# A change to a kernel

A Trainium2 kernel in raw Bass. Each change is traced through the code before it is run; then its result is given, and at the end why.

## The inputs

The reference program's inputs, by name, type and shape:

~~~text
x: float32 [256, 1024]
src: int32 [8192]
dst: int32 [8192]
L0_gnn_W_hh: float32 [2048, 1024]
L0_gnn_b_hh: float32 [1024]
L0_gnn_W_oo: float32 [2048, 1024]
L0_gnn_b_oo: float32 [1024]
L0_gnn_W_ho: float32 [2048, 1024]
L0_gnn_b_ho: float32 [1024]
L0_gnn_W_a: float32 [1024, 1]
L0_gnn_b_a: float32 [1]
L0_gnn_W_hn: float32 [2048, 1024]
L0_gnn_b_hn: float32 [1024]
L0_gnn_W_on: float32 [2048, 1024]
L0_gnn_b_on: float32 [1024]
L1_gnn_W: float32 [1024, 1024]
L1_gnn_a: float32 [1, 2048]
~~~

## The kernel

This version passes the check below. Parts that the changes do not touch are left out, as marked.

~~~python
from contextlib import ExitStack
import concourse.bass as bass
from concourse import mybir
P = 128
N = 256
D = 1024
E = 8192
NH = 64
E_HH, E_OO = 128, 640
E_ST = E_HH + E_OO
E_HO = E - E_ST
JH = E_HO // P
JS = JH // 2
JO = E_OO // P
# ... lines 15 to 30 stand in the diff
SLOPE, EPS_L1, EPS_LN = 0.1, 1e-5, 1e-5
BIG = 3.0e38
F32 = mybir.dt.float32
F32R = mybir.dt.float32r
# ... lines 35 to 40 left out
def gnn_two_layers(nc, x, src, dst, W_hh, b_hh, W_oo, b_oo, W_ho, b_ho, W_a, b_a, W_hn, b_hn, W_on, b_on,
                   L1_W, L1_a, out):
    ctx = ExitStack()
    with ctx:
        def sb(name, shape, dt=F32, stack=ctx):
            return stack.enter_context(nc.sbuf_tensor(name, shape, dt))
        def sem(name):
            return ctx.enter_context(nc.semaphore(name))
# ... lines 49 to 62 left out
        bias_bc = sb("bias_bc", [P, 2, D], F32, before_hi_45)
        before_hi_45.close()
        hi_45 = sb("hi_45", [P, 2, D], F32R)
        before_hi = ExitStack()
        b_ho_bc = sb("b_ho_bc", [P, D], F32, before_hi)
        before_hi.close()
        hi_3 = sb("hi_3", [P, D], F32R)
        ident = sb("ident", [P, P])
        irow = sb("irow", [P, N + 1])
# ... lines 72 to 76 left out
        st_col = sb("st_col", [P, 2, 1 + JO], I32)
        st_colf = sb("st_colf", [P, 2, 1 + JO])
        keys = sb("keys", [P, NL, 3])
        steer = sb("steer", [1, NL + LAG, 4], I32)
        mixed_key = sb("mixed_key", [P, 2, NM])
        mixed_idx = sb("mixed_idx", [P, 2, NM], I32)
        mixed_logit = sb("mixed_logit", [P, NM])
# ... lines 84 to 99 left out
        oh = sb("oh", [P, 2, 2, 2 * P], F32R)
# ... lines 101 to 117 left out
        S_log = sb("S_log", [P, 3, 2, N])
        S_cnt = sb("S_cnt", [P, 3, 2, N])
        regions = ExitStack()
        before_A = ExitStack()
        tabs = sb("tabs", [P, 2, 2, D], F32, before_A)
# ... lines 123 to 126 left out
        A_tab = sb("A_tab", [P, 4, D], F32R, regions)
# ... lines 128 to 133 left out
        B_tab = sb("B_tab", [P, 4, D], F32R, regions)
        before_halves = ExitStack()
        hh_x = sb("hh_x", [P, 2, KC, P], F32, before_halves)
# ... lines 137 to 155 left out
        tcls_i = sb("tcls_i", [P, 3, NL], I32, sort)
# ... lines 157 to 162 left out
        over = sb("over", [P, NC, JH], F32, ranks)
        more = sb("more", [P, NC, NC], F32, ranks)
        ranks.close()
        tile_val = sb("tile_val", [P, JS, 2, NT], BF16, sort)
# ... lines 167 to 179 stand in the diff
        PT = sb("PT", [P, 2, N], F32, last)
        zT_hi = sb("zT_hi", [P, KC, N], F32R, last)
        zT_lo = sb("zT_lo", [P, KC, N], F32R, last)
        z_both = sb("z_both", [P, KC, 2, 2, Q], F32R, last)
        x1 = sb("x1", [P, 2, D], F32, last)
        h1 = sb("h1", [P, 2, D], F32, last)
        y1 = sb("y1", [P, 2, D], F32, last)
        y2 = sb("y2", [P, 2, D], F32, last)
# ... lines 188 to 198 stand in the diff
        ps = ctx.enter_context(nc.psum_tensor("ps", [P, 4096], F32))
        G0, G1 = ps[:, 0:2048], ps[:, 2048:4096]
        def flat(T, a=0, b=KC):
            return T[:, a:b, :].rearrange("p c n -> p (c n)")
        def row_of(t):
# ... lines 204 to 215 stand in the diff
        indices_in = sem("indices_in")
        x_rows_in = sem("x_rows_in")
        tabs_out = [sem(f"tabs_out{k}") for k in range(2)]
# ... lines 219 to 226 stand in the diff
        mixed_scattered = sem("mixed_scattered")
        eps_made = sem("eps_made")
        ident_made = sem("ident_made")
        st_dist_made = sem("st_dist_made")
# ... lines 231 to 239 left out
        dve_done = sem("dve_done")
        setup_done = sem("setup_done")
        pe_step = sem("pe_step")
        act_step = sem("act_step")
        dve_step = sem("dve_step")
# ... lines 245 to 252 left out
        reduced = sem("reduced")
        ends_made = sem("ends_made")
        scaled = sem("scaled")
        quarter_hi = sem("quarter_hi")
# ... lines 257 to 274 left out
        END = {"ooA": 8, "ooB": 16, "hoA": 30, "hh": 40, "hoB": 48, "hn": 76, "upd": 80, "h1": 88}
        UX = END["hoB"] + 2 * NB + 2
# ... lines 277 to 290 left out
        def halves(n):
# ... lines 292 to 294 left out
            if apart(n):
                return hi_apart[n - END["hoB"] - NB], in_place
            return W_hi[:, ring(n), :], W_lo[:, ring(n), :]
        def lo_count(n, pool):
# ... lines 299 to 309 stand in the diff
            return PE_STAGES.index(s) + 1
        def act_at(s):
            return ACT_STAGES.index(s) + 1
        def dve_at(s):
            return DVE_STAGES.index(s) + 1
        block = ctx.enter_context(nc.Block())
        @block.sync
        def _(sp):
# ... lines 318 to 321 left out
            for n, (name, W, k) in enumerate(stream):
# ... lines 323 to 337 left out
                if n == NS - 1:
                    sp.dma_start(bias_bc[:, 1, :], b_oo.partition_broadcast(P)).then_inc(biases_in, 16)
                    sp.dma_start(wa_bc[:], W_a.rearrange("d o -> (d o)").partition_broadcast(P)).then_inc(consts_in, 16)
                    sp.dma_start(ba_bc[:], b_a.partition_broadcast(P)).then_inc(consts_in, 16)
                    for to, b in ((bias_bc[:, 0, :], b_hh), (b_ho_bc[:], b_ho)):
                        sp.dma_start(to, b.partition_broadcast(P)).then_inc(biases_in, 16)
# ... lines 344 to 346 left out
            sp.dma_start(out[P:N, 0:512], y2[:, 1, 0:512]).then_inc(out_in, 16)
            sp.wait_ge(out_in, 48)
        @block.gpsimd
        def _(pool):
            mine = [0]
            def link(ins):
                mine[0] += 1
                ins.then_inc(pool_done, 1)
                pool.wait_ge(pool_done, mine[0])
            ga = nc.gpsimd
            exact = dict(allow_small_or_imprecise_dtypes=True)
            ga.memset(eps_ln[:], EPS_LN).then_inc(eps_made, 1)
# ... lines 359 to 361 left out
            ga.iota(irow[:], pattern=[[1, N + 1]], base=0, channel_multiplier=0, **exact).then_inc(pool_done, 1)
            ga.memset(gate[:], 1.0).then_inc(pool_done, 1)
            ga.memset(tri[:], 1.0).then_inc(pool_done, 1)
            ga.memset(ones_b[:], 1.0).then_inc(pool_done, 1)
            ga.memset(ones_f[:], 1.0).then_inc(pool_done, 1)
            ga.memset(zero_b[:], 0.0).then_inc(pool_done, 1)
# ... lines 368 to 375 left out
            ga.nop().then_inc(setup_done, 1)
            pool.wait_ge(indices_in, 64)
# ... lines 378 to 380 left out
            def lows(a, b):
                for n in range(a, b):
                    if by_pool(n):
                        pool.wait_ge(hi_made, hi_count(n))
                        hi, lo = halves(n)
                        ga.tensor_tensor(lo, W_raw[:, n // 2 % NS, n % 2, :], hi.bitcast(F32), ALU.subtract) \
                          .then_inc(lo_pool, 1)
# ... lines 388 to 390 left out
            def add_targets(t):
                pool.wait_ge(sources_in[t - 1], 16)
                pool.indirect_dma_start(row_of(t), None, tab_dram[1], bass.IndirectOffsetOnAxis(st_col[:, 1, t:t + 1], 0),
                                        compute_op=ALU.add).then_inc(rows_in[t - 1], 16)
            pool.wait_ge(tabs_out[0], 16)
            for t in range(1, JO + 1):
                fetch_sources(t)
            pool.wait_ge(tabs_out[1], 16)
            for t in range(1, JO + 1):
                add_targets(t)
            def ends(t):
                if t >= U:
                    pool.wait_ge(scattered, 1 + JO + t + 2 - U)
                pair = sc[:, t % U:t % U + 2, 0:2, :]
                link(ga.tensor_tensor(pair, irow[:, 1:Q + 1].unsqueeze(1).unsqueeze(1).broadcast_to([P, 2, 2, Q]),
# ... lines 406 to 425 stand in the diff
            for a, b in ((0, 2), (2, NL)):
                if a:
                    pool.wait_ge(chunk_used, END["hh"])
                pool.dma_start(key_rows[:, :, a * P:b * P],
                               key_dram[:, a:b, :].rearrange("k t m -> k (t m)").partition_broadcast(P)) \
                                   .then_inc(keys_back if a else first_keys_back, 16)
            for q in range(2):
                for i, part in enumerate((xT_hi, xT_lo) if q == 0 else (xT_lo, xT_hi)):
                    ga.tensor_copy(x_both[:, :, q, i, :], part[:, :, q * Q:(q + 1) * Q]).then_inc(both_made, 1)
            pool.wait_ge(dve_step, dve_at("hoA_b"))
            pool.wait_ge(ho_out[0], 16)
            fetch_mixed(0)
            fetch_mixed(1)
# ... lines 439 to 486 stand in the diff
                link(ga.memset(pick_f[r:r + 1, Q:Q + P], 1.0))
            link(ga.memset(shift_f[0:Q, :], 0.0))
            link(ga.tensor_copy(shift_f[0:Q, Q:P], ident[0:Q, 0:Q]))
            ga.nop().then_inc(pick_made, 1)
            pool.wait_ge(biases_in, 112)
            ga.tensor_scalar(bias_bc[:, 1, :], bias_bc[:, 1, :], -1.0, None, ALU.mult).then_inc(less_target, 1)
            pool.wait_ge(pe_step, pe_at("x1T1"))
            ga.tensor_scalar(x1[:], x1[:], -1.0, None, ALU.add).then_inc(x1_less_one, 1)
        @block.scalar
        def _(act):
            sa = nc.scalar
            for k, v in enumerate((src, dst)):
                act.dma_start(edges[:, k, :], v[E_ST:E].rearrange("(p j) -> p j", p=P)).then_inc(edges_in, 16)
            for k, v in enumerate((src, dst)):
                act.dma_start(st_col[:, k, 0:1], v[0:E_HH].rearrange("(p j) -> p j", p=P)).then_inc(indices_in, 16)
                act.dma_start(st_col[:, k, 1:], v[E_HH:E_ST].rearrange("(p j) -> p j", p=P)).then_inc(indices_in, 16)
            act.wait_ge(eps_made, 1)
            sa.copy(warm[:, 0:1], eps_ln[:])
            def high(n):
                if n == 0:
                    act.wait_ge(first_in, 16)
                else:
                    act.wait_ge(w_in[n // 2 % NS], 16 * (n // 2 // NS + 1))
                if len(in_ring(n)) > NB and not apart(n):
                    act.wait_ge(chunk_used, in_ring(n)[-1 - NB] + 1)
                sa.copy(halves(n)[0], W_raw[:, n // 2 % NS, n % 2, :]).then_inc(hi_made, 1)
# ... lines 513 to 515 left out
            def x_high(a, b, name):
                act.wait_ge(pe_step, pe_at(name))
                sa.copy(flat(xT_hi, a, b), G0[:, a * N:b * N]).then_inc(act_step, 1)
            def places(k):
                own = slice(k * Q, (k + 1) * Q)
                sa.copy(place_no[:, own, :], irow[:, own].unsqueeze(2).broadcast_to([P, Q, JS])).then_inc(places_made, 1)
# ... lines 522 to 526 left out
            def static_onehots(k):
                act.wait_ge(st_dist_made, 2 * (1 + JO))
                sa.activation(st_oh[:, k, :, :], st_oh[:, k, :, :], ACT.Relu, bias=1.0, scale=-1.0).then_inc(st_oh_made, 1)
# ... lines 530 to 534 left out
            high(2)
            high(3)
            act.wait_ge(setup_done, 1)
            places(0)
            high(4)
            places(1)
            for n in range(5, 10):
# ... lines 542 to 552 stand in the diff
            high(14)
# ... lines 554 to 559 stand in the diff
                high(n)
            act.wait_ge(chunk_used, END["ooB"])
            sa.copy(tabs[:, 1, :, :].rearrange("p h d -> p (h d)"), G0).then_inc(act_step, 1)
            act.wait_ge(act_step, act_at("ooB_out"))
            act.dma_start(tab_dram[1].rearrange("(h p) d -> p h d", p=P), tabs[:, 1, :, :]).then_inc(tabs_out[1], 16)
            for n in (24, 25, 28, 29):
                high(n)
            def take(T, kind, b):
                sa.copy(T[:, kind, :, :].rearrange("p h n -> p (h n)"), bank(b)).then_inc(act_step, 1)
# ... lines 569 to 578 left out
            act.wait_ge(tabs_out[0], 16)
            act.wait_ge(tabs_out[1], 16)
# ... lines 581 to 583 left out
            act.wait_ge(dve_step, dve_at("hoA_lo"))
            for h in range(2):
                sa.copy(rows[:, h, :], G1[:, h * D:(h + 1) * D]).then_inc(act_step, 1)
            act.wait_ge(act_step, act_at("A_rows1"))
            act.dma_start(ho_dram[0].rearrange("(h p) d -> p h d", p=P), rows[:, 0:2, :]).then_inc(ho_out[0], 16)
# ... lines 589 to 605 left out
            def scale_ends(t):
                act.wait_ge(ends_made, t // 2 + 1)
                act.wait_ge(reduced, t + 1)
                sa.activation(sc[:, t % U, 2, :], sc[:, t % U, 1, :], ACT.Copy, scale=keys[:, t, 2:3]) \
                  .then_inc(scaled, 1)
            act.wait_ge(first_keys_back, 16)
            distance(0)
            onehot(0)
            act.wait_ge(keys_back, 16)
# ... lines 615 to 664 stand in the diff
                act.dma_start(bn_rows[:, k, :], b.partition_broadcast(Q)).then_inc(biases_in, 16)
            act.wait_ge(scattered, 1 + JO + NL)
            for q in range(2):
                ins = sa.copy(S_cnt[q * Q:(q + 1) * Q, 2, :, :],
                              G0[0:Q, 0:D].rearrange("p (h q n) -> p q h n", h=2, n=N)[:, q, :, :])
# ... lines 670 to 674 left out
            sa.copy(bn_parts[:], bn_rows).then_inc(act_step, 1)
            high(UX)
            high(UX + 1)
            act.wait_ge(dve_step, dve_at("maxima"))
# ... lines 679 to 683 left out
            for s in range(2):
                act.wait_ge(pe_step, pe_at(f"zT{s}"))
                sa.copy(flat(zT_hi, 4 * s, 4 * s + 4), G0[:, 0:D]).then_inc(act_step, 1)
                act.wait_ge(act_step, act_at(f"zT{s}"))
# ... lines 688 to 692 left out
            act.wait_ge(chunk_used, UX)
# ... lines 694 to 707 left out
            def x1_high(h, a, b, stage_of):
                act.wait_ge(pe_step, pe_at(stage_of))
                sa.copy(xT_hi[:, a:b, h * P:(h + 1) * P],
                        G0[:, h * D + a * P:h * D + b * P].rearrange("p (c n) -> p c n", n=P)).then_inc(act_step, 1)
            act.wait_ge(chunk_used, END["hn"])
            sa.copy(bn_parts[:, 0, :], G0[Q:P, D:2 * D]).then_inc(act_step, 1)
            high(END["upd"])
            act.wait_ge(pe_step, pe_at("q1"))
            sa.copy(bn_parts[:, 1, :], G1[0:Q, 0:D]).then_inc(act_step, 1)
# ... lines 717 to 733 left out
            def h_copy(h, a, b):
                sa.copy(h1[:, h, a:b], G1[:, h * D + a:h * D + b]).then_inc(act_step, 1)
# ... lines 736 to 743 left out
            act.wait_ge(pe_step, pe_at("albc"))
# ... lines 745 to 748 left out
            def positive(h, a, b):
                sa.activation(y1[:, h, a:b], G1[:, h * D + a:h * D + b], ACT.Relu).then_inc(act_step, 1)
# ... lines 751 to 753 left out
            act.wait_ge(pe_step, pe_at("hp0"))
# ... lines 755 to 757 left out
            for part, (a, b) in ((1, (0, 512)), (2, (512, D))):
                act.wait_ge(pe_step, pe_at(f"hp{part}"))
# ... lines 760 to 771 left out
            act.wait_ge(act_step, act_at("out3"))
            act.dma_start(out[P:N, 512:D], y2[:, 1, 512:D]).then_inc(out_in, 16)
        @block.vector
        def _(dve):
            v = nc.vector
            mine = [0]
            def link(ins):
                mine[0] += 1
                ins.then_inc(dve_done, 1)
                dve.wait_ge(dve_done, mine[0])
            said = [0]
            def stage(name):
                assert DVE_STAGES[said[0]] == name, name
                said[0] += 1
                v.nop().then_inc(dve_step, 1)
            def low(n):
                if not by_pool(n):
                    dve.wait_ge(hi_made, hi_count(n))
                    hi, lo = halves(n)
                    v.tensor_tensor(lo, W_raw[:, n // 2 % NS, n % 2, :], hi.bitcast(F32), ALU.subtract).then_inc(lo_made, 1)
            def lows(a, b):
                for n in range(a, b):
                    low(n)
            def x_low(a, b, name):
                dve.wait_ge(act_step, act_at(name))
# ... lines 797 to 799 left out
            def tiles_of(s):
                cols = slice(s * JS, (s + 1) * JS)
                link(v.tensor_tensor(tile_oh[:], slot_b[:, 0, cols].unsqueeze(2).broadcast_to([P, JS, NT]),
                                     irow[:, 0:NT].unsqueeze(1).broadcast_to([P, JS, NT]), ALU.is_equal))
            def tile_values(s, k):
                cols = slice(s * JS, (s + 1) * JS)
                link(v.tensor_tensor(tile_val[:, :, k, :], tile_oh[:],
                                     val[:, k, cols].unsqueeze(2).broadcast_to([P, JS, NT]), ALU.mult))
            def positions_of(s):
                cols = slice(s * JS, (s + 1) * JS)
                link(v.tensor_tensor(pos_oh[:], slot_b[:, 1, cols].unsqueeze(1).broadcast_to([P, P, JS]),
                                     place_no[:], ALU.is_equal))
                stage(f"placed{s}")
# ... lines 813 to 827 left out
            link(v.tensor_tensor_scan(cum[:].rearrange("p c j -> p (c j)"), gate[:].rearrange("p c j -> p (c j)"),
                                      cls_oh[:].rearrange("p c j -> p (c j)"), 0.0, ALU.mult, ALU.add))
            low(3)
            link(v.tensor_copy(tot[:], cum[:, :, JH - 1]))
            stage("tot")
            low(4)
            dve.wait_ge(pe_step, pe_at("totals"))
# ... lines 835 to 848 stand in the diff
            link(v.tensor_reduce(left, more[:], AX, ALU.add))
            link(v.tensor_reduce(full[:], got, AX, ALU.add))
# ... lines 851 to 856 stand in the diff
            link(v.tensor_tensor(rest_of, allc, got, ALU.subtract))
            link(v.tensor_scalar(rest_of, rest_of, 0.0, None, ALU.max))
            link(v.tensor_tensor_scan(shift_by, cw[:, 7, :], rest_of, float(NL * P), ALU.mult, ALU.add))
# ... lines 860 to 919 stand in the diff
                                            accum_out=st_logit[:, t:t + 1]))
            def hh_logit():
                acc = G0[:, 0:D]
                dve.wait_ge(chunk_used, END["hh"])
                link(v.tensor_tensor(acc, acc, bias_bc[:, 0, :], ALU.add))
                link(v.scalar_tensor_tensor(junk[:], acc, 0.0, wa_bc[:], ALU.max, ALU.mult,
# ... lines 926 to 961 left out
            def low_quarter(tab, acc, before, a, b, f=0, width=D):
                for i, q in enumerate(range(a, b)):
                    r = (q % 2) * Q
                    dve.wait_ge(quarter_hi, before + i + 1)
                    link(v.tensor_tensor(tab[Q:P, q, f:f + width], acc[r:r + Q, (q // 2) * D + f:(q // 2) * D + f + width],
                                         tab[0:Q, q, f:f + width].bitcast(F32), ALU.subtract))
            dve.wait_ge(pe_step, pe_at("perm1"))
            placed = bank(2)[:, 0:2 * NT].rearrange("p (k t) -> p k t", k=2)
            link(v.tensor_tensor(key_col[:], placed[:, :, 0:NL], tile_q[:], ALU.subtract))
            link(v.tensor_copy(keys[:, :, 0:2], key_col[:].rearrange("p k t -> p t k")))
# ... lines 972 to 977 stand in the diff
            low(28)
            low(29)
            dve.wait_ge(act_step, act_at("C_hh"))
# ... lines 981 to 993 left out
            dve.wait_ge(act_step, act_at("C_oo"))
# ... lines 995 to 1004 left out
            lows(END["hh"] + NB, END["hoB"])
            for kind, sums in ((1, "L_oo"), (0, "L_hh")):
                dve.wait_ge(act_step, act_at(sums))
                static_means(kind)
# ... lines 1009 to 1016 stand in the diff
            def reduce_tile(t):
                acc = tile_sums(t)
                dve.wait_ge(gathered, t + 1)
# ... lines 1020 to 1039 stand in the diff
            link(v.tensor_tensor(small[:, 2:4], small[:, 2:4], small[:, 44:46], ALU.max))
            link(v.tensor_scalar(small[:, 0:2], small[:, 2:4], -1.0, None, ALU.mult))
            stage("maxima")
            low(UX - 2)
            for h in range(2):
                dve.wait_ge(act_step, act_at(f"soft{h}"))
# ... lines 1046 to 1056 left out
            dve.wait_ge(pe_step, pe_at("PT"))
# ... lines 1058 to 1060 left out
            for s in range(2):
                dve.wait_ge(act_step, act_at(f"zT{s}"))
# ... lines 1063 to 1067 left out
                dve.wait_ge(act_step, act_at(f"both{s}"))
# ... lines 1069 to 1083 left out
            def inverse(a, b, name):
                dve.wait_ge(act_step, act_at(name))
# ... lines 1086 to 1088 left out
            def x1_low(h, a, b, name):
                dve.wait_ge(act_step, act_at(name))
# ... lines 1091 to 1095 left out
            dve.wait_ge(pe_step, pe_at("shift0"))
            residual(G0[:, D:2 * D], slice(0, Q), 0)
            low(END["upd"])
            dve.wait_ge(pe_step, pe_at("shift1"))
# ... lines 1100 to 1126 left out
            dve.wait_ge(pe_step, pe_at("h_0"))
# ... lines 1128 to 1132 left out
            dve.wait_ge(pe_step, pe_at("h_1"))
# ... lines 1134 to 1145 left out
            for h in range(2):
                dve.wait_ge(act_step, act_at(f"exp{h}"))
# ... lines 1148 to 1150 left out
            dve.wait_ge(pe_step, pe_at("sums"))
# ... lines 1152 to 1155 left out
            def elu_and_add(h, a, b, exp, relu, total):
                own = slice(a, b)
                dve.wait_ge(act_step, act_at(exp))
                link(v.scalar_tensor_tensor(y2[:, h, own], y2[:, h, own], 1.0, x1[:, h, own], ALU.min, ALU.add))
                dve.wait_ge(act_step, act_at(relu))
# ... lines 1161 to 1178 left out
        def _(pe):
            mm = nc.tensor.matmul
            said = [0]
            def stage(ins, name):
                assert PE_STAGES[said[0]] == name, name
                said[0] += 1
                ins.then_inc(pe_step, 1)
# ... lines 1186 to 1229 left out
            def hh_dense(a, b):
                for n in range(a, b):
                    row = chunks[n][1]
# ... lines 1233 to 1266 left out
            pe.wait_ge(dve_step, dve_at("xT0a"))
            x_dense(0, 2, G1, 0, END["ooA"])
            pe.wait_ge(dve_step, dve_at("xT0b"))
# ... lines 1270 to 1283 left out
            pe.wait_ge(act_step, act_at("hh_x"))
            x_dense(END["ooA"], END["ooB"], G0)
            pe.wait_ge(dve_step, dve_at("ooA_out"))
            hoA_dense(16, 18)
            pe.wait_ge(act_step, act_at("ooB_out"))
# ... lines 1289 to 1305 left out
            pe.wait_ge(dve_step, dve_at("hoA_lo"))
            pe.wait_ge(act_step, act_at("A_rows1"))
            hoB = (G1, END["hh"], END["hoB"])
            x_dense(END["hh"], END["hh"] + 1, *hoB)
            pe.wait_ge(act_step, act_at("C_hh"))
# ... lines 1311 to 1320 left out
            pe.wait_ge(act_step, act_at("L_hh"))
            open_bank(0)
            open_bank(1)
            def load(t):
                return nc.values_load_multi_w_load_instructions(
                    steer[0:1, t, :], engines=(mybir.EngineType.PE,), min_val=0, max_val=3 * D,
# ... lines 1327 to 1354 stand in the diff
                ins = mm(G0[:, bass.ds(column.with_bounds(min_val=0, max_val=15 * Q), Q)],
                         sc[:, t % U, 1:3, :].rearrange("p r n -> p (r n)"), sc[:, t % U, 0, :],
                         start=False, stop=False, skip_group_check=True)
                ins.then_inc(scattered, 1)
            for _ in range(5):
                mm(bank(2), xT_hi[:, 0, 0:P], flat(xT_hi, 0, 2), start=True, stop=True, skip_group_check=True)
            for t in range(NL):
                of_source, of_target, column, _ = load(t)
# ... lines 1363 to 1370 stand in the diff
                pe.wait_ge(act_step, act_at(f"q{q}_low"))
                for f in range(0, D, 512):
                    ins = mm(ps[:, (2 + 2 * q) * 512 + f:(3 + 2 * q) * 512 + f], shift[0:Q, (1 - q) * Q:(1 - q) * Q + P],
                             bn_parts[:, q, f:f + 512], start=False, stop=False, skip_group_check=True)
                stage(ins, f"shift{q}")
            def update(a, b, parts=(0, 1)):
                for n in range(a, b):
# ... lines 1378 to 1381 left out
                    if n == END["hoB"] + 2:
                        pe.wait_ge(reduced, NL)
                    q = 0 if name == "hn" else 1
                    acc = ps[:, (2 + 2 * q) * 512:(4 + 2 * q) * 512]
# ... lines 1386 to 1392 left out
                    if q == 1 and 1 in parts:
                        for part, Ws in ((hi, (W1, W0)), (lo, (W1,))):
                            for f in range(0, D, 512):
                                for W in Ws:
                                    ins = mm(G1[:, D + f:D + f + 512], part[:, c, P:N], W[:, f:f + 512],
                                             start=first and part is hi and W is W1, stop=final and part is lo)
                            if parts == (1,) and n == END["hn"] and part is hi:
                                add_lows(1)
# ... lines 1401 to 1408 stand in the diff
            update(END["hoB"] + 2, UX - 1)
            pe.wait_ge(dve_step, dve_at("P"))
            for hs in range(2):
                for hd in range(2):
                    ins = nc.tensor.transpose(bank(0)[:, hs * N + hd * P:hs * N + (hd + 1) * P],
                                              S_log[:, 0, hd, hs * P:(hs + 1) * P], ident[:])
            stage(ins, "PT")
            update(UX - 1, UX)
            pe.wait_ge(dve_step, dve_at("PT"))
            for s in range(2):
                if s == 1:
                    pe.wait_ge(dve_step, dve_at("zT0"))
# ... lines 1421 to 1427 left out
                if s == 1:
                    pe.wait_ge(dve_step, dve_at("parts"))
                    for acc, k, columns in ((G0[:, D:2 * D], 0, slice(P, 2 * P)), (G1[:, 0:D], 1, slice(0, P)),
                                            (G1[:, D:2 * D], 1, slice(Q, Q + P))):
                        for f in range(0, D, 512):
                            mm(acc[:, f:f + 512], pick[:, columns], bn_parts[:, k, f:f + 512], start=False, stop=False,
                               skip_group_check=True)
            update(UX + 6, 70)
            pe.wait_ge(dve_step, dve_at("zT1"))
# ... lines 1437 to 1486 left out
            for hd in range(2):
# ... lines 1488 to 1493 left out
                for n in range(2):
                    if hd and n:
                        pe.wait_ge(act_step, act_at("h1_1"))
# ... lines 1497 to 1519 left out
~~~

## The check

Each version is built for the chip and then run in the instruction-level simulator with its race detector on. The run must end, and the outputs must be finite and agree with the reference within bounds. A version can fail by a data race, a semaphore race, a deadlock, NaN or inf, wrong values, a read of memory that it has not written, or a refusal by the build. The simulator fills memory that was never written with NaN and refuses most reads of bytes that still belong to an earlier tile.

## Change 1, to the kernel above

~~~diff
--- before.py
+++ after.py
@@ -15,16 +15,14 @@
 Q = 64
 NC = (N // Q) ** 2
 U = 8
-NL = 50
-NM = 9
-NT = NL + NM + 1
+NL = 58
+NM = 4
+NT = NL + NM
 LAG = 4
 NR = 4
-AHEAD = (14, 17, 20, 23, 26, 29, 32, 35, 38)
+AHEAD = (20, 26, 32, 38)
 MLAG = 6
-MB = 4
-FIRST = (4, 6, 3, 5, 3, 6)
-SOONER = (1, None, 0, 0, None, 1)
+NG = 3
 KC = D // P
 NS = 4
 NB = 4
@@ -167,13 +165,12 @@
         sort.close()
         before_hi_01.close()
         mixed = ExitStack()
-        mixed_oh = sb("mixed_oh", [P, NM, 2, N], BF16, mixed)
+        mixed_dst = sb("mixed_dst", [P, NM, N // Q, 2, Q], F32, mixed)
         mixed.close()
         hi_01 = sb("hi_01", [P, 2, D], F32R, regions)
         behind_hi_01 = sb("behind_hi_01", [P, 2 * P], F32, regions)
         key_rows = sb("key_rows", [P, 2, NL * P], U8, regions)
         mixed_row = sb("mixed_row", [P, D], F32, regions)
-        mixed_op = sb("mixed_op", [P, 2 * N], F32, regions)
         hi_2 = sb("hi_2", [P, D], F32R, regions)
         regions.close()
         last = ExitStack()
@@ -188,11 +185,11 @@
         bn_parts = sb("bn_parts", [Q, 2, D], F32R, last)
         last.close()
         bn_rows = y2[0:Q]
-        hi_apart = [hi_2[:], hi_45[:, 0, :], hi_45[:, 1, :], hi_3[:], hi_01[:, 0, :], hi_01[:, 1, :]]
+        hi_apart = [hi_2[:], hi_3[:], hi_45[:, 1, :], hi_45[:, 0, :], hi_01[:, 0, :], hi_01[:, 1, :]]
         hi_early = [hi_2[:], hi_3[:], hi_w[:], oh[:].rearrange("p a b c -> p (a b c)")]
         soft = junk[:].bitcast(F32)
-        mixed_rows = [b_ho_bc[:], mixed_row[:], bias_bc[:, 0, :], bias_bc[:, 1, :]]
-        mixed_ops = [T.rearrange("p (k n) -> p k n", k=2) for T in (mixed_op[:], soft)]
+        mixed_rows = [b_ho_bc[:], bias_bc[:, 1, :], bias_bc[:, 0, :], mixed_row[:]]
+        mixed_src = [behind_hi_01[:, 0:N], S_log[:, 2, 0, :], S_log[:, 2, 1, :], S_cnt[:, 2, 0, :]]
         tab_dram = [nc.dram_tensor(f"table{k}_scratch", [N, D], F32, kind="Internal").ap() for k in range(2)]
         ho_dram = [nc.dram_tensor(f"ho_table{k}_scratch", [N, D], F32, kind="Internal").ap() for k in range(2)]
         key_dram = nc.dram_tensor("key_rows_scratch", [2, NL, P], U8, kind="Internal").ap()
@@ -204,12 +201,10 @@
             return rows[:, t - 1, :] if t <= NR else last_rows[:]
         def bank(b):
             return ps[:, b * 512:(b + 1) * 512]
-        def first_bank(t):
-            return FIRST[(t - 1) % 6] if t else 2
-        def sooner(t):
-            return SOONER[(t - 1) % 6]
+        def sums_place(t):
+            return (1, 2, 1)[t] if t < NG else 1 + (t + 2) % NG
         def tile_sums(t):
-            return ps[:, first_bank(t) * 512:(first_bank(t) + 2) * 512]
+            return ps[:, sums_place(t) * D:(sums_place(t) + 1) * D]
         x_in = [sem(f"x_in{k}") for k in range(2)]
         first_in = sem("first_in")
         edges_in = sem("edges_in")
@@ -219,8 +214,8 @@
         sources_in = [sem(f"sources_in{t}") for t in range(JO)]
         rows_in = [sem(f"rows_in{t}") for t in range(JO)]
         ho_out = [sem(f"ho_out{k}") for k in range(3)]
-        mixed_src_in = [sem(f"mixed_src_in{k}") for k in range(MB)]
-        mixed_in = [sem(f"mixed_in{k}") for k in range(MB)]
+        mixed_src_in = [sem(f"mixed_src_in{k}") for k in range(NM)]
+        mixed_in = [sem(f"mixed_in{k}") for k in range(NM)]
         mixed_oh_made = sem("mixed_oh_made")
         mixed_reduced = sem("mixed_reduced")
         mixed_made = sem("mixed_made")
@@ -299,11 +294,11 @@
             return sum(split(m) and by_pool(m) == pool for m in range(n + 1))
         PE_STAGES = ["xT0a", "xT0b", "xT1", "totals", "x_rowsT", "perm0", "perm1", "keysT", "hoB_0", "hoB_1", "PT", "zT0", "zT1", "q1", "shift0", "shift1",
                      "x1T0a", "x1T0b", "x1T1", "h_0", "h_1", "albc", "sums", "hp0", "hp1", "hp2"]
-        ACT_STAGES = ["xT0a", "xT0b", "xT1", "hh_x", "ooB_out", "C_hh", "C_oo", "A_rows0", "A_rows1", "L_oo", "L_hh", "B_rows0", "B_rows1", "L_ho", "counts", "parts", "soft0", "soft1", "zT0", "both0", "zT1",
+        ACT_STAGES = ["xT0a", "xT0b", "xT1", "hh_x", "ooB_out", "C_hh", "C_oo", "A_rows0", "A_rows1", "L_oo", "L_hh", "B_rows0", "B_rows1", "counts", "parts", "soft0", "soft1", "zT0", "both0", "zT1",
                       "both1", "q0_low", "q1_low", "sd0", "x1T0a", "sd1", "x1T0b", "x1T1", "h1_0", "h1_1a",
                       "exp0", "exp1", "h1_1", "h_exp0", "h_relu0", "h_exp1", "h_relu1", "h_exp2", "h_relu2", "sd2", "sd3", "out3"]
         DVE_STAGES = ["xT0a", "xT0b", "xT1", "tot", "totals", "columns", "ooA_out", "placed0", "placed1", "keys", "key_u8", "hoA_b",
-                      "hoA_lo", "hoB_lo0", "hoB_lo", "maxima", "P", "PT", "zT0", "parts",
+                      "hoA_lo", "means", "hoB_lo", "maxima", "P", "PT", "zT0", "parts",
                       "zT1", "mean0", "x1_0a", "x1T0a", "x1_0b", "mean1", "x1_1", "x1T0b", "x1T1", "dots0", "dots1a", "al", "dots1",
                       "ET0", "ET1", "row_sums", "mean2", "mean3", "out0", "scale3", "out1"]
         def pe_at(s):
@@ -406,20 +401,19 @@
                                       keys[:, t:t + 2, 0:2].unsqueeze(3).broadcast_to([P, 2, 2, Q]), ALU.subtract))
                 ga.tensor_scalar(pair, pair, 0.0, None, ALU.is_equal).then_inc(ends_made, 1)
             def fetch_mixed(r):
-                if r >= MB:
-                    pool.wait_ge(mixed_reduced, r - MB + 1)
-                pool.indirect_dma_start(mixed_rows[r % MB], None, ho_dram[0],
+                pool.indirect_dma_start(mixed_rows[r], None, ho_dram[0],
                                         bass.IndirectOffsetOnAxis(mixed_idx[:, 0, r:r + 1], 0)) \
-                    .then_inc(mixed_src_in[r % MB], 16)
+                    .then_inc(mixed_src_in[r], 16)
             def add_mixed(r):
-                pool.wait_ge(mixed_src_in[r % MB], 16 * (r // MB + 1))
-                pool.indirect_dma_start(mixed_rows[r % MB], None, ho_dram[1],
+                pool.wait_ge(mixed_src_in[r], 16)
+                pool.indirect_dma_start(mixed_rows[r], None, ho_dram[1],
                                         bass.IndirectOffsetOnAxis(mixed_idx[:, 1, r:r + 1], 0), compute_op=ALU.add) \
-                    .then_inc(mixed_in[r % MB], 16)
+                    .then_inc(mixed_in[r], 16)
             def mixed_onehots(r):
-                for k in range(2):
-                    ga.tensor_scalar(mixed_oh[:, r, k, :], irow[:, 1:N + 1], mixed_key[:, k, r:r + 1], None, ALU.is_equal) \
-                      .then_inc(mixed_oh_made, 1)
+                ga.tensor_scalar(mixed_dst[:, r, :, 0, :], irow[:, 1:N + 1].rearrange("p (q n) -> p q n", n=Q),
+                                 mixed_key[:, 1, r:r + 1], None, ALU.is_equal)
+                ga.tensor_scalar(mixed_src[r], irow[:, 1:N + 1], mixed_key[:, 0, r:r + 1], None, ALU.is_equal) \
+                  .then_inc(mixed_oh_made, 1)
             pool.wait_ge(dve_step, dve_at("key_u8"))
             pool.dma_start(key_dram.rearrange("k t m -> t k m"), key_u8[:]).then_inc(keys_out, 16)
             pool.wait_ge(keys_out, 16)
@@ -439,48 +433,22 @@
             for t in range(0, U, 2):
                 ends(t)
             pool.wait_ge(scattered, 1 + JO)
+            pool.wait_ge(dve_step, dve_at("means"))
             for r in range(NM):
                 mixed_onehots(r)
-            ends(8)
-            pool.wait_ge(ho_out[1], 16)
-            pool.wait_ge(ho_out[2], 16)
-            add_mixed(0)
-            ends(10)
-            add_mixed(1)
-            ends(12)
-            fetch_mixed(2)
-            ends(14)
-            fetch_mixed(3)
-            ends(16)
-            add_mixed(2)
-            ends(18)
-            add_mixed(3)
-            ends(20)
-            fetch_mixed(4)
-            ends(22)
-            fetch_mixed(5)
-            ends(24)
-            add_mixed(4)
-            ends(26)
-            add_mixed(5)
-            fetch_mixed(6)
-            ends(28)
-            fetch_mixed(7)
-            ends(30)
-            add_mixed(6)
-            fetch_mixed(8)
-            ends(32)
-            add_mixed(7)
-            ends(34)
-            add_mixed(8)
-            ends(36)
-            lows(END["hoB"], END["hoB"] + 1)
-            ends(38)
-            lows(END["hoB"] + 1, END["hoB"] + 2)
-            for t in range(40, NL, 2):
+            for t in range(U, NL, 2):
                 ends(t)
-                lows(END["hoB"] + t // 2 - 18, END["hoB"] + t // 2 - 17)
-            lows(END["hoB"] + 7, UX - 2)
+                if t == 12:
+                    pool.wait_ge(ho_out[1], 16)
+                    pool.wait_ge(ho_out[2], 16)
+                    add_mixed(0)
+                    add_mixed(1)
+                if t in (14, 16):
+                    fetch_mixed(t // 2 - 5)
+                if t in (22, 24):
+                    add_mixed(t // 2 - 9)
+                if t % 4 == 2 and 18 <= t <= 46:
+                    lows(END["hoB"] + t // 4 - 4, END["hoB"] + t // 4 - 3)
             pool.wait_ge(gathered, NL)
             link(ga.memset(pick_f[:], 0.0))
             for r in (0, Q // 2):
@@ -542,11 +510,9 @@
                 high(n)
             act.wait_ge(pe_step, pe_at("x_rowsT"))
             sa.copy(hh_x[:].rearrange("p k c n -> p (k c n)"), G0).then_inc(act_step, 1)
-            high(10)
-            high(11)
-            act.wait_ge(dve_step, dve_at("ooA_out"))
-            act.dma_start(tab_dram[0].rearrange("(h p) d -> p h d", p=P), tabs[:, 0, :, :]).then_inc(tabs_out[0], 16)
-            high(12)
+            for n in range(10, 13):
+                high(n)
+            act.wait_ge(dve_step, dve_at("columns"))
             static_distances(0, 2)
             high(13)
             static_distances(2, 4)
@@ -554,6 +520,8 @@
             static_distances(4, 6)
             high(15)
             static_onehots(0)
+            act.wait_ge(dve_step, dve_at("ooA_out"))
+            act.dma_start(tab_dram[0].rearrange("(h p) d -> p h d", p=P), tabs[:, 0, :, :]).then_inc(tabs_out[0], 16)
             high(16)
             static_onehots(1)
             for n in (17, 20, 21):
@@ -615,50 +583,45 @@
             distance(1)
             onehot(1)
             def target_rows(h):
-                sa.copy(bias_bc[:, h, :], G1[:, h * D:(h + 1) * D]).then_inc(act_step, 1)
+                to = mixed_rows[2 + h]
+                sa.copy(to, G1[:, h * D:(h + 1) * D]).then_inc(act_step, 1)
                 act.wait_ge(act_step, act_at(f"B_rows{h}"))
-                act.dma_start(ho_dram[1][h * P:(h + 1) * P, :], bias_bc[:, h, :]).then_inc(ho_out[1 + h], 16)
+                act.dma_start(ho_dram[1][h * P:(h + 1) * P, :], to).then_inc(ho_out[1 + h], 16)
             def mixed_ends(r):
-                act.wait_ge(mixed_oh_made, 2 * r + 2)
-                if r >= 2:
-                    act.wait_ge(mixed_scattered, r - 1)
-                sa.copy(mixed_ops[r % 2][:, 1, :], mixed_oh[:, r, 1, :]).then_inc(mixed_made, 1)
+                act.wait_ge(mixed_oh_made, r + 1)
                 act.wait_ge(mixed_reduced, r + 1)
-                sa.activation(mixed_ops[r % 2][:, 0, :], mixed_oh[:, r, 0, :], ACT.Copy, scale=mixed_logit[:, r:r + 1]) \
+                sa.activation(mixed_dst[:, r, :, 1, :], mixed_dst[:, r, :, 0, :], ACT.Copy, scale=mixed_logit[:, r:r + 1]) \
                   .then_inc(mixed_made, 1)
             act.wait_ge(ho_out[0], 16)
             act.wait_ge(pe_step, pe_at("hoB_0"))
             table_high(B_tab, G1, 0, 2)
             act.wait_ge(pe_step, pe_at("hoB_1"))
             table_high(B_tab, G1, 2, 4, 0, D // 2)
-            act.wait_ge(dve_step, dve_at("hoB_lo0"))
             target_rows(0)
             act.wait_ge(chunk_used, END["hoB"])
             table_high(B_tab, G1, 2, 4, D // 2, D // 2)
             act.wait_ge(dve_step, dve_at("hoB_lo"))
             target_rows(1)
-            homes_free = {19: 7, 21: 8, 22: 9}
-            high_at = {3: 0, 6: 1, 9: 2, 12: 3, 15: 4, 19: 5, 21: 6, 22: 7}
+            rows_free = {5: 1, 6: 2, 7: 3}
             for j in range(1, NL // 2):
                 if j > 1:
                     onehot(j)
                 if j + 1 < NL // 2:
                     distance(j + 1)
-                if j in homes_free:
-                    act.wait_ge(mixed_reduced, homes_free[j])
-                if j in high_at:
-                    high(END["hoB"] + high_at[j])
+                if j % 3 == 2 and END["hoB"] + j // 3 < UX:
+                    if j // 3 in rows_free:
+                        act.wait_ge(mixed_reduced, rows_free[j // 3])
+                    if j // 3 == 8:
+                        act.wait_ge(mixed_scattered, NM)
+                    high(END["hoB"] + j // 3)
                 if j >= 2:
                     scale_ends(2 * j - 4)
                     scale_ends(2 * j - 3)
                 for r in range(NM):
                     if (AHEAD[r] + 4) // 2 == j:
                         mixed_ends(r)
-            act.wait_ge(mixed_scattered, NM)
-            take(S_log, 2, 2)
             for t in range(NL - 4, NL):
                 scale_ends(t)
-            high(UX - 2)
             high(UX - 1)
             act.wait_ge(gathered, NL)
             for k, b in enumerate((b_hn, b_on)):
@@ -835,14 +798,17 @@
             link(v.tensor_copy(totals[:].rearrange("p a c -> p (a c)"), bank(0)[:, 0:2 * NC]))
             stage("totals")
             low(5)
+            dve.wait_ge(indices_in, 64)
+            link(v.tensor_copy(st_colf[:], st_col[:]))
+            stage("columns")
             pre, allc = totals[:, 0, :], totals[:, 1, :]
             got, left, first, limit, rest_of, shift_by = (cw[:, k, :] for k in range(6))
             link(v.memset(cw[:, 7, :], 1.0))
             link(v.tensor_copy(cwi[:, 2, :], allc))
             link(v.tensor_scalar(cwi[:, 0, :], cwi[:, 2, :], 7, None, ALU.logical_shift_right))
             link(v.tensor_scalar(cwi[:, 1, :], cwi[:, 2, :], P - 1, None, ALU.bitwise_and))
+            low(6)
             link(v.tensor_copy(cw[:, 0:2, :], cwi[:, 0:2, :]))
-            low(6)
             link(v.scalar_tensor_tensor(left, left, float(NC), irow[:, 0:NC], ALU.mult, ALU.subtract))
             link(v.tensor_tensor(more[:], left.unsqueeze(1).broadcast_to([P, NC, NC]),
                                  left.unsqueeze(2).broadcast_to([P, NC, NC]), ALU.is_gt))
@@ -851,6 +817,7 @@
             link(v.tensor_scalar(left, left, full[:, 0:1], float(NL), ALU.add, ALU.is_lt))
             link(v.tensor_tensor(got, got, left, ALU.add))
             link(v.tensor_tensor_scan(limit, cw[:, 7, :], got, 0.0, ALU.mult, ALU.add))
+            low(7)
             link(v.tensor_tensor(first, limit, got, ALU.subtract))
             link(v.tensor_scalar(cw[:, 2:4, :], cw[:, 2:4, :], float(NL), float(P), ALU.min, ALU.mult))
             link(v.tensor_tensor(got, limit, first, ALU.subtract))
@@ -860,60 +827,50 @@
             link(v.tensor_tensor(shift_by, shift_by, rest_of, ALU.subtract))
             link(v.tensor_tensor(shift_by, shift_by, limit, ALU.subtract))
             link(v.scalar_tensor_tensor(first, first, -1.0, pre, ALU.add, ALU.add))
-            low(7)
+            low(8)
             link(v.tensor_tensor(cum[:], cum[:], first.unsqueeze(2).broadcast_to([P, NC, JH]), ALU.add))
             link(v.tensor_tensor(over[:], cum[:], limit.unsqueeze(2).broadcast_to([P, NC, JH]), ALU.is_ge))
-            low(8)
+            low(9)
             link(v.tensor_tensor(over[:], over[:], shift_by.unsqueeze(2).broadcast_to([P, NC, JH]), ALU.mult))
             link(v.tensor_tensor(cum[:], cum[:], over[:], ALU.add))
-            low(9)
+            low(10)
             link(v.tensor_tensor(cum[:], cum[:], cls_oh[:], ALU.mult))
             link(v.tensor_reduce(cls[:], cum[:].rearrange("p c j -> p j c"), AX, ALU.add))
+            low(11)
             link(v.tensor_copy(slot_i[:, 0, :], cls[:]))
             link(v.tensor_scalar(slot_i[:, 1, :], slot_i[:, 0, :], 7, None, ALU.logical_shift_right))
             link(v.tensor_scalar(slot_i[:, 2, :], slot_i[:, 0, :], P - 1, None, ALU.bitwise_and))
             link(v.tensor_copy(slot_b[:], slot_i[:, 1:3, :]))
-            dve.wait_ge(indices_in, 64)
-            link(v.tensor_copy(st_colf[:], st_col[:]))
-            stage("columns")
+            low(12)
             tiles_of(0)
             dve.wait_ge(chunk_used, END["ooA"])
             dve.wait_ge(biases_in, 48)
             table_out(0)
-            low(10)
+            low(13)
             table_out(1)
             stage("ooA_out")
-            low(11)
+            low(14)
             tile_values(0, 0)
-            low(12)
+            lows(15, 17)
             tile_values(0, 1)
-            lows(13, 16)
+            low(17)
             dve.wait_ge(places_made, 2)
             positions_of(0)
+            tiles_of(1)
+            lows(20, 22)
+            dve.wait_ge(pe_step, pe_at("perm0"))
+            tile_values(1, 0)
+            tile_values(1, 1)
+            positions_of(1)
+            lows(24, 26)
             link(v.tensor_scalar(got, limit, 1.0 / P, None, ALU.mult))
             link(v.tensor_tensor(cle[:], got.unsqueeze(1).broadcast_to([P, NL, NC]),
                                  irow[:, 0:NL].unsqueeze(2).broadcast_to([P, NL, NC]), ALU.is_le))
             link(v.tensor_reduce(tcls[:, 0, :], cle[:], AX, ALU.add))
-            low(16)
             link(v.tensor_scalar(tcls_i[:, 0, :], tcls[:, 0, :], float(NC - 1), None, ALU.min))
             link(v.tensor_scalar(tcls_i[:, 1, :], tcls_i[:, 0, :], 2, None, ALU.logical_shift_right))
             link(v.tensor_scalar(tcls_i[:, 2, :], tcls_i[:, 0, :], 3, None, ALU.bitwise_and))
-            link(v.scalar_tensor_tensor(tcls_i[:, 0, :], tcls_i[:, 2, :], 4.0, tcls_i[:, 1, :], ALU.mult, ALU.add))
-            link(v.memset(steer[:], 0))
-            for c in range(2):
-                link(v.tensor_scalar(steer[0:1, 0:NL, c], tcls_i[0:1, 1 + c, :], float(D), None, ALU.mult))
-            link(v.tensor_scalar(steer[0:1, LAG:, 2], tcls_i[0:1, 0, :], float(Q), None, ALU.mult))
             link(v.tensor_scalar(tile_q[:], tcls_i[:, 1:3, :], float(Q), None, ALU.mult))
-            low(17)
-            tiles_of(1)
-            low(20)
-            low(21)
-            dve.wait_ge(pe_step, pe_at("perm0"))
-            tile_values(1, 0)
-            tile_values(1, 1)
-            positions_of(1)
-            low(24)
-            low(25)
             def oo_logit(t):
                 dve.wait_ge(rows_in[t - 1], 16)
                 link(v.scalar_tensor_tensor(junk[:], row_of(t), 0.0, wa_bc[:], ALU.max, ALU.mult,
@@ -972,6 +929,11 @@
             link(v.tensor_copy(mixed_key[:], placed[:, :, NL:NL + NM]))
             link(v.tensor_scalar(mixed_idx[:], mixed_key[:], -1.0, 0.0, ALU.add, ALU.max))
             stage("keys")
+            link(v.scalar_tensor_tensor(tcls_i[:, 0, :], tcls_i[:, 2, :], 4.0, tcls_i[:, 1, :], ALU.mult, ALU.add))
+            link(v.memset(steer[:], 0))
+            for c in range(2):
+                link(v.tensor_scalar(steer[0:1, 0:NL, c], tcls_i[0:1, 1 + c, :], float(D), None, ALU.mult))
+            link(v.tensor_scalar(steer[0:1, LAG:, 2], tcls_i[0:1, 0, :], float(Q), None, ALU.mult))
             dve.wait_ge(pe_step, pe_at("keysT"))
             link(v.tensor_scalar(key_u8[:].rearrange("t k m -> t (k m)"), bank(3)[0:NL, 0:2 * P], 0.0, None, ALU.max))
             stage("key_u8")
@@ -1009,8 +971,8 @@
             top = soft.rearrange("p (h n) -> p h n", h=2)
             link(v.tensor_tensor(top, S_log[:, 0, :, :], S_log[:, 1, :, :], ALU.max))
             link(v.tensor_reduce(small[:, 44:46], top, AX, ALU.max))
+            stage("means")
             low_quarter(B_tab, G1, 4, 0, 2)
-            stage("hoB_lo0")
             low_quarter(B_tab, G1, 6, 2, 4, 0, D // 2)
             low_quarter(B_tab, G1, 8, 2, 4, D // 2, D // 2)
             stage("hoB_lo")
@@ -1020,20 +982,18 @@
                 v.scalar_tensor_tensor(acc, acc, 0.0, wa_bc[:], ALU.max, ALU.mult,
                                        accum_out=keys[:, t, 2:3]).then_inc(reduced, 1)
             def reduce_mixed(r):
-                row = mixed_rows[r % MB]
-                dve.wait_ge(mixed_in[r % MB], 16 * (r // MB + 1))
+                row = mixed_rows[r]
+                dve.wait_ge(mixed_in[r], 16)
                 v.scalar_tensor_tensor(row, row, 0.0, wa_bc[:], ALU.max, ALU.mult,
                                        accum_out=mixed_logit[:, r:r + 1]).then_inc(mixed_reduced, 1)
             for t in range(NL):
                 if t in AHEAD:
                     reduce_mixed(AHEAD.index(t))
                 reduce_tile(t)
-            dve.wait_ge(act_step, act_at("L_ho"))
             dve.wait_ge(scattered, 1 + JO + NL)
             for q in range(2):
-                link(v.tensor_tensor(S_log[q * Q:(q + 1) * Q, 2, :, :],
-                                     G0[Q:P, 0:D].rearrange("p (h q n) -> p q h n", h=2, n=N)[:, q, :, :],
-                                     S_log[q * Q:(q + 1) * Q, 2, :, :], ALU.add))
+                link(v.tensor_copy(S_log[q * Q:(q + 1) * Q, 2, :, :],
+                                   G0[Q:P, 0:D].rearrange("p (h q n) -> p q h n", h=2, n=N)[:, q, :, :]))
             dve.wait_ge(act_step, act_at("counts"))
             mean_logits(2)
             link(v.tensor_reduce(small[:, 2:4], S_log[:, 2, :, :], AX, ALU.max))
@@ -1327,28 +1287,24 @@
                     skip_runtime_bounds_check_because="columns by their making")[1]
             def gather(t, sq, dq):
                 pe.wait_ge(oh_made, t // 2 + 1)
-                if t in (1, 2):
-                    pe.wait_ge(act_step, act_at(f"B_rows{t - 1}"))
-                for n in ((1, 0) if sooner(t) else (0, 1)):
-                    if t >= 3:
-                        pe.wait_ge(reduced, t - 2 if n == sooner(t) else t - 1)
-                    for k, (tab, q) in enumerate(((A_tab, sq), (B_tab, dq))):
-                        if t == 0 and k == 1:
-                            pe.wait_ge(dve_step, dve_at("hoB_lo"))
-                        ins = mm(bank(first_bank(t) + n), oh[:, t // 2 % 2, k, t % 2 * P:(t % 2 + 1) * P],
+                if t in (1, 3):
+                    pe.wait_ge(act_step, act_at(f"B_rows{t // 2}"))
+                if t not in (0, 1, 3):
+                    pe.wait_ge(reduced, {2: 1, 4: 3, 5: 2}.get(t, t - NG + 1))
+                acc = tile_sums(t)
+                for k, (tab, q) in enumerate(((A_tab, sq), (B_tab, dq))):
+                    if t == 0 and k == 1:
+                        pe.wait_ge(dve_step, dve_at("hoB_lo"))
+                    for n in range(2):
+                        ins = mm(acc[:, n * 512:(n + 1) * 512], oh[:, t // 2 % 2, k, t % 2 * P:(t % 2 + 1) * P],
                                  tab[:].rearrange("p q d -> p (q d)")[:, n * 512:][:, bass.ds(q, 512)],
                                  start=(k == 0), stop=(k == 1))
                 ins.then_inc(gathered, 1)
-            def count_mixed(r):
-                pe.wait_ge(mixed_oh_made, 2 * r + 2)
-                for q in range(4):
-                    mm(G0[0:Q, q * N:(q + 1) * N], mixed_oh[:, r, 1, q * Q:(q + 1) * Q], mixed_oh[:, r, 0, :],
-                       start=False, stop=False, skip_group_check=True)
             def scatter_mixed(r):
-                pe.wait_ge(mixed_made, 2 * r + 2)
-                for h in range(2):
-                    ins = mm(bank(2)[:, h * N:(h + 1) * N], mixed_ops[r % 2][:, 1, h * P:(h + 1) * P], mixed_ops[r % 2][:, 0, :],
-                             start=(r == 0 and h == 0), stop=(r == NM - 1), skip_group_check=True)
+                pe.wait_ge(mixed_made, r + 1)
+                for q in range(N // Q):
+                    ins = mm(G0[:, q * N:(q + 1) * N], mixed_dst[:, r, q, :, :].rearrange("p r n -> p (r n)"), mixed_src[r],
+                             start=False, stop=False, skip_group_check=True)
                 ins.then_inc(mixed_scattered, 1)
             def scatter(t, column):
                 pe.wait_ge(scaled, t + 1)
@@ -1363,8 +1319,6 @@
                 gather(t, of_source, of_target)
                 if t >= LAG:
                     scatter(t - LAG, column)
-                if t in AHEAD:
-                    count_mixed(AHEAD.index(t))
                 if t - MLAG in AHEAD:
                     scatter_mixed(AHEAD.index(t - MLAG))
             def add_lows(q):
@@ -1401,8 +1355,7 @@
                     if 1 in parts:
                         ins.then_inc(chunk_used, 1)
             pe.wait_ge(both_made, 4)
-            pe.wait_ge(reduced, NL - 2)
-            pe.wait_ge(act_step, act_at("L_ho"))
+            pe.wait_ge(reduced, NL - (NL + 1) % NG)
             update(END["hoB"], END["hoB"] + 2)
             for t in range(NL - LAG, NL):
                 scatter(t, load(t + LAG)[2])
~~~

### Trace

1. Hunks in order.
- Constants: NL 50→58, NM 9→4, NT 60→62, `AHEAD = (20, 26, 32, 38)`, `NG = 3`.
- `mixed_oh` (BF16) becomes `mixed_dst` [P,4,4,2,64] F32; `mixed_op` is removed.
- `hi_apart` and `mixed_rows` are reordered; new `mixed_src` views on `behind_hi_01`, `S_log[:,2]`, `S_cnt[:,2,0]`.
- `sums_place`: tile sums in banks 2-3, 4-5, 6-7.
- One `mixed_src_in` and `mixed_in` semaphore per r.
- Stages: `L_ho` is dropped; `hoB_lo0` gives way to `means`.
- Pool: fetch, add and one-hot code; new wait on `means`; new `ends` loop.
- ACT: `tab_dram[0]` store later; `target_rows` writes `mixed_rows[2+h]`; the wait on `hoB_lo0` is removed; new `high` schedule.
- DVE: `columns` earlier, lows shifted, `steer` block moved after `keys`; final add becomes a copy.
- PE: `gather`, `scatter_mixed` into G0, tail waits.

2. Space for `mixed_dst`. It takes 4·4·2·64·4 = 8192 bytes, against 9·2·256·2 = 9216 before. The tiles opened after `mixed.close()` are `hi_01` with 2·1024·4 = 8192 bytes, then `behind_hi_01`. So `mixed_dst` covers `hi_01` exactly and `mixed_src[0]` lies just behind it. `key_rows` grows by 2·8·128 = 2048 bytes and `mixed_op` frees 2048. The other NL-sized tiles are small or left out, so no total can be formed.

3. Slot capacity. `shift_by` starts at NL·128 = 7424 = E_HO. Capacity is 62·128 = 7936, so the overflow slots number 512. `placed` uses 2·62 = 124 columns of bank 2. `bank(3)[0:NL]` uses 58 partitions. Both fit their memory.

4. Removed wait in `target_rows(0)`. ACT now runs `table_high(B_tab, G1, 2, 4, 0, D // 2)` and then directly `sa.copy(to, G1[:, 0:D])` with h = 0. That reads G1 columns 0..1023, banks 4 and 5, on all 128 partitions. DVE runs `low_quarter(B_tab, G1, 4, 0, 2)`. For q = 0 it waits `quarter_hi >= 5` and reads `acc[0:64, 0:1024]`. For q = 1 it waits `quarter_hi >= 6` and reads `acc[64:128, 0:1024]`. These are banks 4 and 5 as well. In the passing version `stage("hoB_lo0")` followed these two instructions and ACT waited for it before the copy.

Does another line order the two engines now? ACT's waits between `table_high(B_tab, G1, 0, 2)` and the copy are `pe_at("hoB_1")` only, plus whatever `table_high` holds; its body is left out. DVE's next wait after q = 0, 1 is `quarter_hi >= 7`, met by a `table_high` copy issued before `target_rows(0)`, so it does not place DVE after the copy. `means` is staged before the low quarters and only Pool waits for it. `hoB_lo` is waited for by ACT only before `target_rows(1)`. No printed line orders the ACT read of banks 4-5 against the DVE reads of banks 4-5.

Is read against read harmful? The Trainium skill, page "PSUM — Partial Sum Buffer", states that two engines on one bank and quadrant at once raise a collision error, a ScalarE read with a VectorE read included, and that the guard must go by bank. This is an unordered same-bank pair on every schedule: a PSUM bank conflict.

5. Destination of `target_rows`. h = 0 writes `bias_bc[:,0,:]`, as before. h = 1 writes `mixed_row`, in the `regions` area behind `key_rows`. Its offset is 8192+1024+14848 = 24064, against 22016 before. Which earlier tiles held those bytes is left out. Pool's `fetch_mixed(2)` and `fetch_mixed(3)` at t = 14, 16 overwrite these rows after `ho_out[1]` and `ho_out[2]` were waited for at t = 12, which closes the reuse.

6. `fetch_mixed(1)` now writes `bias_bc[:,1,:]` early, after `hoA_b` and `ho_out[0]`. That row held `b_oo`, apparently read by `table_out` before `ooA_out`, which precedes `hoA_b` on DVE. The `table_out` body is left out.

7. `mixed_onehots`. The first `tensor_scalar` into `mixed_dst[:, r, :, 0, :]` carries no increment; only the second, into `mixed_src[r]`, raises `mixed_oh_made`. ACT reads the first output after `mixed_oh_made >= r+1`. The Trainium skill, page "GPSIMD Engine Reference", gives each core its own partitions in FIFO order and completes an instruction when all eight cores are done. That suggests the first write has landed, but no semaphore sits on it, so it remains a possible race report. The writes into `S_log[:,2]` and `S_cnt[:,2,0]` follow `means`. The final DVE copy into `S_log[:,2]` waits `scattered >= 1+5+58 = 64`, and those matmuls come after `scatter_mixed(3)` at t = 44 on PE.

8. `hi_apart` reuse. With NB = 4, `high(48+i)` uses `hi_apart[i-4]`, issued at j = 3i+2.
- i = 5, j = 17: `hi_3`, over `b_ho_bc` = row 0, waits `mixed_reduced >= 1`.
- i = 6, j = 20: `hi_45[:,1]` = row 1, waits 2.
- i = 7, j = 23: `hi_45[:,0]` = row 2, waits 3.
- i = 8, j = 26: `hi_01[:,0]` over `mixed_dst`, waits `mixed_scattered >= 4`.

UX = 58, so `high(57)` follows the loop. All of 48..57 are issued once. `mixed_ends` runs at j = 12, 15, 18, 21, so `mixed_made` reaches 4 before the wait at j = 26, and no cycle forms there.

9. Pool `lows`. t = 18, 22, …, 46 give n = 48..55; DVE's `low(UX - 2)` covers 56. At t = 18 `high(48)` was issued at j = 2. At t = 46, n = 55 needs j = 23. Before that point ACT has scaled tiles up to 41, and `ends(46)` needs `scattered >= 46`, tile 39. Tile 40 onward needs ends already made. The chain advances. `add_mixed(2)` and `add_mixed(3)` at t = 22, 24 precede the reductions at tiles 32 and 38.

10. Gather places. t = 0..6 give 1, 2, 1, 3, 1, 2, 3.
- Tile 1 (banks 4-5) waits `B_rows0`; tile 3 (banks 6-7) waits `B_rows1`; DVE's G1 reads are covered by `hoB_lo` at t = 0.
- Tile 2 waits `reduced >= 1`, tile 4 waits 3, tile 5 waits 2.
- Tile 6 waits 4, which is tile 3; tile 57 waits 55, and tile 54 shares place 3.

Tail: `reduced >= 58 - 59%3 = 56` covers tile 55, the last in place 1 (banks 2-3), where q = 0 accumulates. The rest waits `reduced >= NL`. Each reuse is closed.

11. `scatter_mixed`. lhsT is [128,128] F32, rhs [128,256] F32, and the output has 256 columns inside banks 0-1, opened by `open_bank`. Rows 0..63 receive counts and rows 64..127 logits, matching `scatter`. `steer` is now written after `keys`; PE loads it after `hoB_lo`-earlier waits such as `dve_at("hoA_lo")`, a later DVE stage than the linked writes. Pool's `means` wait depends on ACT's `L_hh`, which needs nothing from the later Pool code.

12. Weighing. The counts, aliases and gather waits close. Step 4 leaves an ACT read and DVE reads of banks 4-5 with no ordering line, present on every schedule and met before the tile loop; only the unprinted `table_high` could alter that. The unsignalled Pool write of step 7 is a later, possible race. The forecast is a PSUM bank conflict.

Verdict before the run: it fails with a data race (chance of passing: 40 in 100).

### Result

The version failed with a data race.

~~~text
PsumBankConflict: PSUM bank conflict (core 0): DVE READ(ps) and the earlier Activation READ(ps) both use PSUM bank 4, partitions 0-31, and nothing orders them: the earlier instruction is Activation instruction #82 and engine DVE is only synchronized with Activation instructions through #78.
Prior Instruction I-602 : ACT TensorCopy out=[dt.float32@bias_bc_set:[[2048, 128], [1, 1024]]] in=[dt.float32@ps_set+2048:[[4096, 128], [1, 1024]]]  update:S[act_step]++1
Current Instruction I-1458 : DVE TensorTensor wait:S[quarter_hi]>=5 out=[dt.float32r@B_tab_set+262144:[[4096, 64], [1, 1024]]] in=[dt.float32@ps_set+2048:[[4096, 64], [1, 1024]], dt.float32@B_tab_set:[[4096, 64], [1, 1024]]] op=AluOpType.subtract  update:S[dve_done]++1
~~~

## Trying a fix

Step 4 found it: I-602 is the copy of `target_rows(0)`, Activation #82, and I-1458 the first `low_quarter`, waiting `quarter_hi` >= 5; DVE knows Activation only through #78. A DVE stage after quarters 0 and 1 must again hold back that copy.

~~~diff
--- before.py
+++ after.py
@@ -299,5 +299,5 @@
                       "exp0", "exp1", "h1_1", "h_exp0", "h_relu0", "h_exp1", "h_relu1", "h_exp2", "h_relu2", "sd2", "sd3", "out3"]
         DVE_STAGES = ["xT0a", "xT0b", "xT1", "tot", "totals", "columns", "ooA_out", "placed0", "placed1", "keys", "key_u8", "hoA_b",
-                      "hoA_lo", "means", "hoB_lo", "maxima", "P", "PT", "zT0", "parts",
+                      "hoA_lo", "means", "hoB_lo0", "hoB_lo", "maxima", "P", "PT", "zT0", "parts",
                       "zT1", "mean0", "x1_0a", "x1T0a", "x1_0b", "mean1", "x1_1", "x1T0b", "x1T1", "dots0", "dots1a", "al", "dots1",
                       "ET0", "ET1", "row_sums", "mean2", "mean3", "out0", "scale3", "out1"]
@@ -598,4 +598,5 @@
             act.wait_ge(pe_step, pe_at("hoB_1"))
             table_high(B_tab, G1, 2, 4, 0, D // 2)
+            act.wait_ge(dve_step, dve_at("hoB_lo0"))
             target_rows(0)
             act.wait_ge(chunk_used, END["hoB"])
@@ -974,4 +975,5 @@
             stage("means")
             low_quarter(B_tab, G1, 4, 0, 2)
+            stage("hoB_lo0")
             low_quarter(B_tab, G1, 6, 2, 4, 0, D // 2)
             low_quarter(B_tab, G1, 8, 2, 4, D // 2, D // 2)
~~~

Both DVE reads of banks 4 and 5 are linked before `hoB_lo0`, so the ACT copy comes after them. The stage needs `quarter_hi` 5 and 6, raised by the earlier `table_high`, so no cycle forms; list and calls keep one order. `means` stays for Pool. What remains is a fault the first one hid: the unsignalled Pool write of step 7, or an overlap in left-out allocations. These look less likely than a pass. Chance of passing: 80 in 100.

The patched version passed the check.

The run confirms that the restored `hoB_lo0` order closes the conflict and that no second fault lay behind it for the check; it was not run on a chip. The body of `table_high`, which the try takes to raise `quarter_hi`, is left out; that the run ended shows that no cycle formed. The patch cures the fault and gives up the overlap of the copy with quarters 0 and 1. By the printed code, and not run, moving `target_rows(0)` behind ACT's wait for `hoB_lo` would serve too, with more order than needed.

## Why change 1 failed

The rule comes from the Trainium skill, page "PSUM — Partial Sum Buffer": two engines on one bank and quadrant at once collide, reads against reads included. Before the change, `stage("hoB_lo0")` after `low_quarter(B_tab, G1, 4, 0, 2)` and ACT's wait for it protected the pair. On a chip, if the reads overlap, that page gives status 1004 and wrong data for colliding readers (not run).

The trace in hindsight. Step 4 decided it. Step 7 says too much where it puts all 64 counted matmuls after `scatter_mixed(3)`: at t = 44 `scatter(40)` is issued first, so only those of tiles 41 to 57 follow it on PE. The wait for 64 needs these as well, so the order that the step concludes holds.

The message settles that the left-out body of `table_high` does not order the pair. Steps 5 and 6 rested on left-out lines. Step 7's unsignalled Pool write into `mixed_dst` stands unchanged in the patched version, so the checker accepts it.

To carry over. When a change drops a stage or a wait between two of TensorE, ScalarE and VectorE, list the PSUM banks and quadrants each engine touches on both sides of the removed wait. Two reads of one bank and quadrant by different engines need an order just as a write does.
